# A change to a kernel

A Trainium2 kernel in raw Bass. Each change is traced through the code before it is run; then its result is given, and at the end why.

## The inputs

From the reference program:

~~~python
kernel_name = 'mk_macaron_d2_jaxref_r8_8a33c1'
~~~

The reference program's inputs, by name, type and shape:

~~~text
L0_attn_x: float32 [4, 512, 128]
L0_attn_in_proj_w: float32 [512, 128]
L0_attn_conv_w: float32 [256, 1, 4]
L0_attn_conv_b: float32 [256]
L0_attn_x_proj_w: float32 [33, 256]
L0_attn_dt_proj_w: float32 [256, 1]
L0_attn_dt_proj_b: float32 [256]
L0_attn_A_log: float32 [256, 16]
L0_attn_D: float32 [256]
L0_attn_out_proj_w: float32 [128, 256]
L0_ffn_w1_w: float32 [512, 128]
L0_ffn_w1_s: float32 [512]
L0_ffn_w2_w: float32 [512, 128]
L0_ffn_w2_s: float32 [512]
L0_ffn_h1_w: float32 [512, 512]
L0_ffn_h1_s: float32 [512]
L0_ffn_h2_w: float32 [512, 512]
L0_ffn_h2_s: float32 [512]
L0_ffn_w3_w: float32 [128, 512]
L0_ffn_w3_s: float32 [128]
L1_attn_Wq: float32 [128, 1024]
L1_attn_bq: float32 [1024]
L1_attn_Wkv: float32 [128, 256]
L1_attn_bkv: float32 [256]
L1_attn_Wo: float32 [1024, 128]
L1_ffn_gate_w: float32 [64, 128]
L1_ffn_gate_bias: float32 [64]
L1_ffn_Wg: float32 [64, 88, 128]
L1_ffn_Wu: float32 [64, 88, 128]
L1_ffn_Wd: float32 [64, 128, 88]
L1_ffn_Sg: float32 [176, 128]
L1_ffn_Su: float32 [176, 128]
L1_ffn_Sd: float32 [128, 176]
~~~

## The kernel

This version passes the check below. Parts that the changes do not touch are left out, as marked.

~~~python
from contextlib import ExitStack
import numpy as np
import concourse.bass as bass
from concourse import mybir
P = 128
T = 512
NB = 4
NT = T * NB
HID = 512
HC = HID // P
DS = 16
MC = 2
HEADS = 8
E, I = 64, 88
# ... lines 15 to 17 left out
NTT = NT // P
# ... lines 19 to 27 left out
C_CONV, C_CB, C_DTW, C_DTB, C_D = 17, 25, 27, 29, 31
C_ALOG, C_BQ, C_BK, C_EPS = 33, 65, 73, 74
NCOL = 75
R_GB, R_BV, NROW = 0, 64, 192
# ... lines 32 to 36 left out
def program(nc, d):
    ctx = ExitStack()
    with ctx:
# ... lines 40 to 45 left out
        xn_hi = sb("xn_hi", [P, NT], F32R)
        xn_lo = sb("xn_lo", [P, NT], F32R)
        ln_c = sb("ln_c", [P, NT])
        ln_t = sb("ln_t", [P, NT])
        cols = sb("cols", [P, NCOL])
# ... lines 51 to 53 left out
        rstd = sb("rstd", [P, NTT])
# ... lines 55 to 91 left out
        with ExitStack() as layer:
# ... lines 93 to 95 left out
            pt_hi, pt_lo = lb("pt_hi", [P, 3, T], F32R), lb("pt_lo", [P, 3, T], F32R)
# ... lines 97 to 108 left out
            with ExitStack() as s:
# ... lines 110 to 114 left out
                eh, el = fb("eh", [P, 4, 3, P], F32R), fb("el", [P, 4, 3, P], F32R)
# ... lines 116 to 121 left out
            with ExitStack() as s:
# ... lines 123 to 125 left out
                o_hi, o_lo = fb("o_hi", [P, 2, T], F32R), fb("o_lo", [P, 2, T], F32R)
                o32 = fb("o32", [P, T])
# ... lines 128 to 130 left out
                q32 = fb("q32", [P, 2, T])
                q_hi, q_lo = fb("q_hi", [P, 2, T], F32R), fb("q_lo", [P, 2, T], F32R)
        ps = ctx.enter_context(nc.psum_tensor("ps", [P, 8, T], F32))
# ... lines 134 to 150 left out
                return self.sems[name], self.base[name] + n
        def group(tag, counts, runs):
            sems = {n: sem(f"{tag}_{n}") for n in counts}
            primed.extend(sems.values())
            return [Signals(sems, {n: 1 + k * c for n, c in counts.items()}) for k in range(runs)]
        primed, primed_all, primed_first = [], sem("primed_all"), sem("primed_first")
        TILES = 4 + 2 * CH
        ROUTE_STEPS = 24
        LN = group("ln", dict.fromkeys("mean centred squared var dev inv spread normed xn_hi xn_lo".split(), NB), 6)
        LN4A = LN[4]
        LN5A = LN4B = Signals(LN4A.sems, {n: base + 2 for n, base in LN4A.base.items()})
        LN5B = Signals(LN4A.sems, {n: base + 4 for n, base in LN4A.base.items()})
        F1, F2 = group("ffn", {"gate": 4 * NB, "up": 4 * NB, "silu": 4 * NB, "hidden": 4 * NB, "mid": 8 * NB, "gelu": 8 * NB,
                               "hid_hi": 12 * NB, "hid_lo": 12 * NB, "out": NB, "x_new": NB}, 2)
        first_primed = len(primed)
        R1, R2 = group("route", {"small_in": 32, "small_hi": 2, "small_lo": 2, "logits": NB, "scores": NB, "route": ROUTE_STEPS * NB,
                                 "rw_t": NB, "rwt": NB, "rw_out0": 16, "rw_out1": 16}, 2)
        E1A, E1B, E2A, E2B = group("moe", {"wg_hi": CH, "wg_lo": CH, "wd_hi": CH, "wd_lo": CH, "x_new": 2}
                                   | {f"raw_in{c}": 16 * (CH // 4) for c in range(4)} | {f"rw_in{c}": 48 * (CH // 4) for c in range(4)}
                                   | dict.fromkeys("gate up silu gated weighted h_hi h_lo down".split(), TILES), 4)
        M, = group("mix", dict.fromkeys((
            "raw_in taps_in w_hi w_lo cw cw_hi cw_lo dt_w sel_set x_even x_odd conv zproj xc_raw sz_raw xc sz xs_hi xs_lo "
            "bcproj dtproj bc_hi bc_lo v vabs e ln dt du b_spread c_spread da db h c_copy hc y_sum ylin "
# ... lines 174 to 180 stand in the diff
        def start_phase(eng, k):
            eng.wait_ge(phase_end, 4 * k)
        def cut(b):
            return slice(b * T, (b + 1) * T)
# ... lines 185 to 190 left out
        def split_lo(eng, lo, full, hi):
            return eng.tensor_tensor(lo, full, hi.bitcast(F32), ALU.subtract)
        def spin(pe, bank, n):
            for _ in range(n):
                pe.matmul(ps[:, bank, 0:P], mean_w[:, :], mean_w[:, :], start=True, stop=True, skip_group_check=True)
        loads = []
        def load_table(act, function):
            act.activation(unused[:, len(loads):len(loads) + 1], cols[:, C_EPS:C_EPS + 1], function)
            loads.append(function)
        def spread_rstd(pe, L, b, bank):
            pe.wait_ge(*L("inv", b + 1))
            for t in range(4):
                r = rstd[:, 4 * b + t:4 * b + t + 1]
                last = pe.transpose(ps[:, bank, t * P:(t + 1) * P], r.broadcast_to([P, P]), ident)
            last.then_inc(L["spread"], 1)
        def ln_pe(pe, L, between=lambda b: None, arrive=lambda b: None):
            def mean(b):
                arrive(b)
                pe.matmul(ps[:, b, :], mean_w[:, :], x[:, cut(b)], start=True, stop=True).then_inc(L["mean"], 1)
            def var(b):
                pe.wait_ge(*L("squared", b + 1))
# ... lines 212 to 214 left out
                last.then_inc(L["var"], 1)
            def spread(b):
                spread_rstd(pe, L, b, 4 + b)
            mean(0)
            mean(1)
            var(0)
            mean(2)
            var(1)
            spread(0)
            mean(3)
            var(2)
            spread(1)
            between(0)
            var(3)
            spread(2)
            between(1)
            spread(3)
        def banks_free(pe, L):
            pe.wait_ge(*L("centred", NB))
            pe.wait_ge(*L("normed", NB))
        def ln_dve(dve, L, between=lambda step: None):
            def centre(b):
                dve.wait_ge(*L("mean", b + 1))
                dve.tensor_tensor(ln_c[:, cut(b)], x[:, cut(b)], ps[:, b, :], ALU.subtract).then_inc(L["centred"], 1)
            def inverse(b):
                r = rstd[:, 4 * b:4 * b + 4]
                dve.wait_ge(*L("dev", b + 1))
                dve.reciprocal(r, r).then_inc(L["inv"], 1)
            def normalise(b):
                dve.wait_ge(*L("spread", b + 1))
                dve.tensor_tensor(ln_c[:, cut(b)], ln_c[:, cut(b)], ps[:, 4 + b, :], ALU.mult).then_inc(L["normed"], 1)
# ... lines 246 to 261 left out
        def ln_act(act, L, between=lambda step: None):
            load_table(act, ACT.Sqrt)
            def square(b):
                act.wait_ge(*L("centred", b + 1))
                act.activation(ln_t[:, cut(b)], ln_c[:, cut(b)], ACT.Square).then_inc(L["squared"], 1)
            def deviation(b):
                act.wait_ge(*L("var", b + 1))
                act.activation(rstd[:, 4 * b:4 * b + 4], ps[:, 4 + b, 0:4], ACT.Sqrt, bias=cols[:, C_EPS:C_EPS + 1]).then_inc(L["dev"], 1)
            def high(b):
                act.wait_ge(*L("normed", b + 1))
                split_hi(act, xn_hi[:, cut(b)], ln_c[:, cut(b)]).then_inc(L["xn_hi"], 1)
# ... lines 273 to 287 left out
        def ln_pool(pool, L):
            for b in range(NB):
                pool.wait_ge(*L("xn_hi", b + 1))
                split_lo(pool, xn_lo[:, cut(b)], ln_c[:, cut(b)], xn_hi[:, cut(b)]).then_inc(L["xn_lo"], 1)
        MEAN_BANK, VAR_BANK, SPREAD_BANK = 4, 6, 7
        def one_mean(pe, L, b, bank=MEAN_BANK):
            pe.matmul(ps[:, bank, :], mean_w[:, :], x[:, cut(b)], start=True, stop=True).then_inc(L["mean"], 1)
        def one_var(pe, L, b, bank=VAR_BANK):
            pe.wait_ge(*L("squared", b + 1))
# ... lines 297 to 299 left out
            last.then_inc(L["var"], 1)
        def one_spread(pe, L, b, bank=SPREAD_BANK):
            spread_rstd(pe, L, b, bank)
        def one_centre(dve, L, b, bank=MEAN_BANK):
            dve.wait_ge(*L("mean", b + 1))
            dve.tensor_tensor(ln_c[:, cut(b)], x[:, cut(b)], ps[:, bank, :], ALU.subtract).then_inc(L["centred"], 1)
        def one_inverse(dve, L, b):
            r = rstd[:, 4 * b:4 * b + 4]
            dve.wait_ge(*L("dev", b + 1))
            dve.reciprocal(r, r).then_inc(L["inv"], 1)
        def one_normalise(dve, L, b, bank=SPREAD_BANK):
            dve.wait_ge(*L("spread", b + 1))
            dve.tensor_tensor(ln_c[:, cut(b)], ln_c[:, cut(b)], ps[:, bank, :], ALU.mult).then_inc(L["normed"], 1)
        def one_square(act, L, b):
            act.wait_ge(*L("centred", b + 1))
            act.activation(ln_t[:, cut(b)], ln_c[:, cut(b)], ACT.Square).then_inc(L["squared"], 1)
        def one_deviation(act, L, b, bank=VAR_BANK):
            act.wait_ge(*L("var", b + 1))
            act.activation(rstd[:, 4 * b:4 * b + 4], ps[:, bank, 0:4], ACT.Sqrt, bias=cols[:, C_EPS:C_EPS + 1]).then_inc(L["dev"], 1)
        def one_high(act, L, b):
            act.wait_ge(*L("normed", b + 1))
            act.wait_ge(primed_all, 1)
            split_hi(act, xn_hi[:, cut(b)], ln_c[:, cut(b)]).then_inc(L["xn_hi"], 1)
        def one_low(pool, L, b):
            pool.wait_ge(*L("xn_hi", b + 1))
            split_lo(pool, xn_lo[:, cut(b)], ln_c[:, cut(b)], xn_hi[:, cut(b)]).then_inc(L["xn_lo"], 1)
        LAST = NB - 1
        def route_logits(pe, R, L, b, bank):
            pe.wait_ge(*R1("small_lo", 1))
            pe.wait_ge(*L("xn_lo", b + 1))
# ... lines 330 to 360 left out
        def route_find(dve, b, k):
            one = [v.unsqueeze(2) for v in r_k]
            total = r_k[3][:, 0:4]
            if k == 1:
                bias = rows[:, R_GB:R_GB + E].unsqueeze(1).broadcast_to([P, 4, E])
# ... lines 366 to 427 left out
        def ffn_pe(pe, S, L, N, R):
            def gate(b, o):
                g = slice(W_G + o * P, W_G + (o + 1) * P)
                mm3(pe, ps[:, o, :], wh[:, g], wl[:, g], xn_hi[:, cut(b)], xn_lo[:, cut(b)], True, True).then_inc(S["gate"], 1)
            def first_gates(step):
                if step == 0:
                    pe.wait_ge(*L("centred", NB))
                    pe.wait_ge(*L("xn_lo", 1))
# ... lines 436 to 439 left out
            def block_(i):
                for o in range(HC):
                    u = slice(W_U + o * P, W_U + (o + 1) * P)
                    if i and o == 3:
                        pe.wait_ge(*S("x_new", i))
# ... lines 445 to 447 left out
                    mm3(pe, ps[:, 4 + o, :], wh[:, u], wl[:, u], xn_hi[:, cut(i)], xn_lo[:, cut(i)], True, True).then_inc(S["up"], 1)
                for layer_, (w0, bank) in enumerate(((W_H1, 0), (W_H2, 4))):
                    if S is F1 and layer_ == 1:
                        pe.wait_ge(w_lo[2], 2)
                    for k in range(HC):
# ... lines 453 to 463 left out
                        for o in range(HC):
                            if layer_ == 0 and k == 0:
                                pe.wait_ge(*S("silu", 4 * i + o + 1))
                            if i and layer_ == 1 and k == 0 and o == 3:
                                pe.wait_ge(*N("normed", i))
                            if R and i == 0 and layer_ == 1 and k == 0 and o == 3:
                                pe.wait_ge(*L("normed", NB))
# ... lines 471 to 475 left out
                for k in range(HC):
# ... lines 477 to 479 left out
                    if i + 1 < NB and k < HC - 1:
                        if k == 0:
                            pe.wait_ge(*L("xn_lo", i + 2))
# ... lines 483 to 495 left out
            else:
                pe.wait_ge(*L("xn_lo", 1))
# ... lines 498 to 501 left out
        def ffn_act(act, S, N, R, L):
            def block_(i):
                if R and i == 1:
                    moe_act(act, R)
                for o in range(HC):
                    act.wait_ge(*S("gate", 4 * i + o + 1))
                    act.activation(f_s[:, o, :], ps[:, o, :], ACT.Silu, scale=cols[:, C_W1 + o:C_W1 + o + 1]).then_inc(S["silu"], 1)
# ... lines 509 to 513 left out
                for layer_, (c0, bank) in enumerate(((C_H1, 0), (C_H2, 4))):
                    for o in range(HC):
                        act.wait_ge(*S("mid", 8 * i + 4 * layer_ + o + 1))
                        act.wait_ge(*S("hid_lo", 12 * i + 4 * layer_ + o + 1))
                        act.activation(f_h[:, o, :], ps[:, bank + o, :], ACT.Gelu, scale=cols[:, c0 + o:c0 + o + 1]).then_inc(S["gelu"], 1)
# ... lines 519 to 530 left out
        def weights_low(eng, k, part, parts):
            n = (FFN_CUTS[k + 1] - FFN_CUTS[k]) // parts
            w = slice(FFN_CUTS[k] + part * n, FFN_CUTS[k] + (part + 1) * n)
            split_lo(eng, wl[:, w], w_raw[:, w], wh[:, w]).then_inc(w_lo[k], 1)
# ... lines 535 to 538 left out
        def ffn_dve(dve, S, N, R, L):
            def split(i, layer_, o):
                q = 4 * layer_ + o
                dve.tensor_copy(hid_hi[:, layer_, o, :], f_h[:, o, :]).then_inc(S["hid_hi"], 1)
                dve.wait_ge(*S("hid_hi", 12 * i + q + 1))
                split_lo(dve, hid_lo[:, layer_, o, :], f_h[:, o, :], hid_hi[:, layer_, o, :]).then_inc(S["hid_lo"], 1)
            def block_(i):
                for o in range(HC):
                    dve.wait_ge(*S("up", 4 * i + o + 1))
                    dve.wait_ge(*S("silu", 4 * i + o + 1))
# ... lines 549 to 573 left out
                dve.scalar_tensor_tensor(x[:, cut(i)], ps[:, 3, :], w3_half[:, :], x[:, cut(i)], ALU.mult, ALU.add).then_inc(S["x_new"], 1)
            for i in range(NB):
                block_(i)
        def ffn_pool(pool, N, R, L, between=lambda b: None):
# ... lines 578 to 611 left out
        def early_centre(dve, L, b):
            dve.wait_ge(*L("mean", b + 1))
            dve.tensor_tensor(normed_early(b)[0], x[:, cut(b)], ps[:, FREE_BANK, :], ALU.subtract).then_inc(L["centred"], 1)
        def early_inverse(dve, L, b):
            r = rstd[:, 4 * b:4 * b + 4]
            dve.wait_ge(*L("dev", b + 1))
            dve.reciprocal(r, r).then_inc(L["inv"], 1)
        def early_normalise(dve, L, b):
            dve.wait_ge(*L("spread", b + 1))
            dve.tensor_tensor(normed_early(b)[0], normed_early(b)[0], ps[:, FREE_BANK, :], ALU.mult).then_inc(L["normed"], 1)
        def early_square(act, L, b):
            act.wait_ge(*L("centred", b + 1))
            act.activation(normed_early(b)[1], normed_early(b)[0], ACT.Square).then_inc(L["squared"], 1)
        def early_deviation(act, L, b):
            act.wait_ge(*L("var", NB - 1))
            act.activation(rstd[:, 4 * b:4 * b + 4], ps[:, FREE_BANK, 4 * b:4 * b + 4], ACT.Sqrt, bias=cols[:, C_EPS:C_EPS + 1]).then_inc(L["dev"], 1)
        def early_high(act, L, b):
            act.wait_ge(*L("normed", b + 1))
            split_hi(act, xn_hi[:, cut(b)], normed_early(b)[0]).then_inc(L["xn_hi"], 1)
        def early_low(pool, L, b):
            pool.wait_ge(*L("xn_hi", b + 1))
            split_lo(pool, xn_lo[:, cut(b)], normed_early(b)[0], xn_hi[:, cut(b)]).then_inc(L["xn_lo"], 1)
        def mix_pe(pe, L, N):
# ... lines 635 to 643 left out
            def z_proj(i, m, bank):
                w = slice(M_IN + (MC + m) * P, M_IN + (MC + m + 1) * P)
                mm3(pe, ps[:, bank, :], mh[:, w], ml[:, w], xn_hi[:, cut(i)], xn_lo[:, cut(i)], True, True).then_inc(M["zproj"], 1)
# ... lines 647 to 672 left out
            pe.wait_ge(*L("normed", NB))
# ... lines 674 to 690 left out
            def ahead(i, q):
                if i == NB - 1:
# ... lines 693 to 695 left out
                    if q == 4:
                        pe.wait_ge(*N("centred", 1))
                        early_mean(pe, N, 1)
                    if q == 13:
                        pe.wait_ge(*M("x_new", NB - 1))
# ... lines 701 to 703 left out
                    if q in (22, 25, 28):
                        b = (q - 22) // 3
                        if b:
                            pe.wait_ge(*N("normed", b))
# ... lines 708 to 722 left out
                if i + 2 < NB:
                    if q == 21:
                        pe.wait_ge(*M("v", 2 * i + 4))
                        pe.wait_ge(*L("xn_lo", i + 3))
# ... lines 727 to 755 left out
            def finish(i, q):
                if q == 0 and i == NB - 1:
                    total(i, ITEMS - 1)
                if q == 10:
# ... lines 760 to 763 left out
                    elif i + 1 < NB:
                        pe.wait_ge(*N("centred", 2))
                    else:
                        pe.wait_ge(*N("normed", NB - 1))
# ... lines 768 to 774 left out
            pe.wait_ge(*L("normed", NB))
# ... lines 776 to 784 left out
        def mix_act(act, L, N):
            def conv_bias(m):
                return cols[:, C_CB + m:C_CB + m + 1]
            def x_raw(i, m, bank):
                act.wait_ge(*M("x_even", 2 * i + m + 1))
                after(act, "ylin", 2 * (i - 2))
                act.activation(xc[:, i % 3, m, :], ps[:, bank, :], ACT.Identity, bias=conv_bias(m)).then_inc(M["xc_raw"], 1)
# ... lines 792 to 810 left out
            def step_raw(i, bank):
                act.wait_ge(*M("dtproj", i + 1))
                after(act, "da", 32 * (i - 1))
                for m in range(MC):
                    act.activation(dt[:, i % 2, m, :], ps[:, bank, :], ACT.Identity, scale=cols[:, C_DTW + m:C_DTW + m + 1],
                                   bias=cols[:, C_DTB + m:C_DTB + m + 1]).then_inc(M["v"], 1)
# ... lines 817 to 820 left out
            def softplus_exp(i):
                act.wait_ge(*M("vabs", i + 1))
                act.activation(du[:, i % 2, :, :], du[:, i % 2, :, :], ACT.Exp, scale=-1.0).then_inc(M["e"], 1)
            def softplus_ln(i):
                act.wait_ge(*M("e", i + 1))
                act.activation(du[:, i % 2, :, :], du[:, i % 2, :, :], ACT.Ln, bias=1.0).then_inc(M["ln"], 1)
# ... lines 827 to 840 left out
            act.activation(neg_a[:, :], cols[:, C_ALOG:C_ALOG + MC * DS], ACT.Exp).then_inc(M["aexp"], 1)
# ... lines 842 to 889 left out
            def finish(i, q):
                if q == 0 and i == NB - 1:
                    early_high(act, N, NB - 2)
                if q == 9:
                    after(act, "out", i)
                    for m in range(MC):
                        act.wait_ge(*M("gated", 2 * i + m + 1))
                        split_hi(act, g_hi[:, m, :], m_y[:, m, :]).then_inc(M["g_hi"], 1)
            scan_items(item, ahead, finish)
        def mix_dve(dve, L, N):
# ... lines 900 to 909 left out
            def bc_low(i, bank):
                dve.wait_ge(*M("bc_hi", i + 1))
                split_lo(dve, bc[2 * DS:4 * DS, cut(i)], ps[0:2 * DS, bank, :], bc[0:2 * DS, cut(i)]).then_inc(M["bc_lo"], 1)
            def softplus_end(i):
                dve.wait_ge(*M("ln", i + 1))
# ... lines 915 to 923 left out
            for m in range(MC):
                split_lo(dve, xs_lo[:, m, :], xc[:, 0, m, :], xs_hi[:, m, :]).then_inc(M["xs_lo"], 1)
# ... lines 926 to 966 left out
            def finish(i, q):
# ... lines 968 to 972 left out
                if q == 2 and i == NB - 1:
                    dve.wait_ge(*M("sz", 2 * i + 2))
                    for m in range(MC):
                        dve.wait_ge(*M("ylin", 2 * i + m + 1))
                        dve.tensor_tensor(m_y[:, m, :], m_y[:, m, :], sz[:, i % 3, m, :], ALU.mult).then_inc(M["gated"], 1)
                if q == 5 and i == NB - 1:
                    for m in range(MC):
                        dve.wait_ge(*M("g_hi", 2 * i + m + 1))
                        split_lo(dve, g_lo[:, m, :], m_y[:, m, :], g_hi[:, m, :]).then_inc(M["g_lo"], 1)
                if q == 12:
                    dve.wait_ge(*M("out", i + 1))
                    dve.tensor_tensor(x[:, cut(i)], x[:, cut(i)], ps[:, FREE_BANK, :], ALU.add).then_inc(M["x_new"], 1)
            input_term(0, 0)
            scan_items(item, ahead, finish)
        def mix_pool(pool, N):
# ... lines 988 to 996 left out
            def x_low(i, m):
                pool.wait_ge(*M("xs_hi", i + 1))
                split_lo(pool, xs_lo[:, m, :], xc[:, i % 3, m, :], xs_hi[:, m, :]).then_inc(M["xs_lo"], 1)
# ... lines 1000 to 1004 left out
            def finish(i, q):
                if i < NB - 1:
                    if q in (2, 3):
# ... lines 1008 to 1010 left out
                        pool.tensor_tensor(m_y[:, m, :], m_y[:, m, :], sz[:, i % 3, m, :], ALU.mult).then_inc(M["gated"], 1)
                    if q in (6, 7):
                        m = q - 6
                        pool.wait_ge(*M("g_hi", 2 * i + m + 1))
                        split_lo(pool, g_lo[:, m, :], m_y[:, m, :], g_hi[:, m, :]).then_inc(M["g_lo"], 1)
# ... lines 1016 to 1018 left out
        SHARED, PER, AHEAD, SLOTS = 2, 8, 3, 4
        ROUNDS = CH // SLOTS
        ORDERED = tuple((j // 2, j % 2) for j in range(PER))
        CLOSING = tuple((j % 4, j // 4) for j in range(PER))
        PREPARED = (E1B, E2A)
        FREE_BANKS = (2, 3)
        def in_round(i, j):
# ... lines 1026 to 1039 stand in the diff
            c, b = k % 2, k // 2
            g = slice(S_G + c * I, S_G + (c + 1) * I)
            u = slice(S_U + c * I, S_U + (c + 1) * I)
            gate_up(pe, S, half, shared_tile(k), sh[:, g], sl[:, g], sh[:, u], sl[:, u], b, I)
        def moe_pe(pe, S, half, R, L, ahead, N):
            first, second = ahead or (None, None)
            def down(t, dh, dl, b, buf, start, stop, rows_):
                pe.wait_ge(*S("h_lo", t + 1))
                if isinstance(t, int) and t == 0:
                    pe.wait_ge(*S("silu", 2))
                mm3(pe, ps[:, b, :], dh, dl, e_hi[0:rows_, buf, :], e_lo[0:rows_, buf, :], start, stop).then_inc(S["down"], 1)
# ... lines 1051 to 1054 left out
            def expert_gate_up(i, j, tiles=ORDERED):
                c, b = tiles[j]
                if b == 0:
                    pe.wait_ge(*S("wg_lo", SLOTS * i + c + 1))
                gate_up(pe, S, half, in_round(i, j), eh[:, c, 1, :], el[:, c, 1, :], eh[:, c, 2, :], el[:, c, 2, :], b, P)
            def expert_down(i, j, tiles=ORDERED):
                c, b = tiles[j]
                if b == 0:
                    pe.wait_ge(*S("wd_lo", SLOTS * i + c + 1))
                down(in_round(i, j), eh[:, c, 0, :], el[:, c, 0, :], b, (j + SHARED) % 4, isinstance(i, int) and (i, j) == (0, 1),
                     tiles is CLOSING and (c, b) == (3, 0), P)
            def beside(t):
# ... lines 1067 to 1074 stand in the diff
                if t == 8:
                    one_var(pe, L[0], second, 3)
                if t == 13 and first in L[1]:
                    one_spread(pe, L[0], first, 2)
                if t == 15:
                    one_spread(pe, L[0], second, 3)
                if t == 21 and first in L[1]:
                    pe.wait_ge(*L[0]("normed", first + 1))
                    route_logits(pe, R, L[0], first, 2)
                if t == 23:
                    pe.wait_ge(*L[0]("normed", second + 1))
# ... lines 1086 to 1088 left out
                    route_turn(pe, R, first, 2)
                if t == 79:
                    pe.wait_ge(*R("scores", second + 1))
                    route_turn(pe, R, second, 3)
            if S not in PREPARED:
# ... lines 1094 to 1100 stand in the diff
                beside(t)
            def round_(i, then=ORDERED):
                for j in range(PER):
                    k = j + AHEAD
                    expert_gate_up(i + k // PER, k % PER, then if k >= PER else ORDERED)
                    expert_down(i, j)
                    if isinstance(i, int):
                        beside(in_round(i, j))
# ... lines 1109 to 1117 left out
            for j in range(PER + 2):
                if N and j == 6:
                    one_var(pe, N, begin, 2)
                if j + AHEAD < PER:
                    expert_gate_up(ROUNDS - 1, j + AHEAD, CLOSING)
                elif j + AHEAD < PER + 2:
                    shared_gate_up(pe, S, half, j + AHEAD - PER + 2)
                if N and j == 4:
                    pe.wait_ge(*S("x_new", 1))
                    pe.wait_ge(*R("rwt", second + 1))
                    one_mean(pe, N, begin, 2)
                if N and j == 6:
                    one_spread(pe, N, begin, 3)
# ... lines 1131 to 1146 left out
        def attention_low(dve, k):
            part = slice(k * (NA // ATT_PARTS), (k + 1) * (NA // ATT_PARTS))
            dve.wait_ge(a_hi, k + 1)
            split_lo(dve, al[:, part], a_raw[:, part], ah[:, part]).then_inc(a_lo, 1)
        def gate_up_high(act, S, i, c):
            act.wait_ge(*S(f"raw_in{c}", 16 * i + 16))
            if not (isinstance(i, int) and i == 0):
                act.wait_ge(*S("up", in_round(i - 1, 2 * c + 2)))
            act.activation(eh[:, c, 1:3, :], e_raw[:, c, 1:3, :], ACT.Identity).then_inc(S["wg_hi"], 1)
        def down_high(act, S, i, c):
            if not (isinstance(i, int) and i == 0):
                act.wait_ge(*S("down", in_round(i - 1, 2 * c + 2)))
            act.activation(eh[:, c, 0, :], e_raw[:, c, 0, :], ACT.Identity).then_inc(S["wd_hi"], 1)
        def moe_act_tiles(act, S, half, R, L, ahead, N):
            first, second = ahead or (None, None)
            def silu(t, buf, rows_):
# ... lines 1163 to 1169 stand in the diff
                if not (isinstance(t, int) and t < 4):
                    act.wait_ge(*S("down", t - 3))
                split_hi(act, e_hi[0:rows_, buf, :], e_h[0:rows_, buf, :]).then_inc(S["h_hi"], 1)
            def beside(t):
                if first is None:
# ... lines 1175 to 1179 left out
                if t == 10:
                    if first in L[1]:
                        one_deviation(act, L[0], first, 2)
                    one_deviation(act, L[0], second, 3)
                    load_table(act, ACT.Silu)
# ... lines 1185 to 1188 left out
                if t == 26:
# ... lines 1190 to 1192 left out
                    load_table(act, ACT.Silu)
# ... lines 1194 to 1199 left out
            if S not in PREPARED:
                gate_up_high(act, S, 0, 0)
            silu(0, 0, I)
            for t in range(SHARED):
                silu(t + 1, (t + 1) % 4, I if t + 1 < SHARED else P)
                high(t, t, I)
                if S not in PREPARED:
# ... lines 1207 to 1214 left out
            def round_(i):
                for j in range(PER):
                    t = in_round(i, j)
                    silu(t + 1, (j + SHARED + 1) % 4, P)
# ... lines 1219 to 1249 left out
        def moe_pool(pool, R):
            pool.wait_ge(*R("small_hi", 1))
            split_lo(pool, sl[:, :], s_raw[:, :], sh[:, :]).then_inc(R["small_lo"], 1)
            pool.wait_ge(*R("small_hi", 2))
            split_lo(pool, sd_l[:, :, :], sd_raw[:, :, :], sd_h[:, :, :]).then_inc(R["small_lo"], 1)
        def gate_up_low(pool, S, i, c):
            pool.wait_ge(*S("wg_hi", SLOTS * i + c + 1))
            split_lo(pool, el[:, c, 1:3, :], e_raw[:, c, 1:3, :], eh[:, c, 1:3, :]).then_inc(S["wg_lo"], 1)
        def down_low(pool, S, i, c):
            pool.wait_ge(*S("wd_hi", SLOTS * i + c + 1))
            split_lo(pool, el[:, c, 0, :], e_raw[:, c, 0, :], eh[:, c, 0, :]).then_inc(S["wd_lo"], 1)
        def moe_pool_tiles(pool, S, half, R, L, ahead, N):
            first, second = ahead or (None, None)
            def low(t, buf, rows_):
                pool.wait_ge(*S("h_hi", t + 1))
                split_lo(pool, e_lo[0:rows_, buf, :], e_h[0:rows_, buf, :], e_hi[0:rows_, buf, :]).then_inc(S["h_lo"], 1)
# ... lines 1266 to 1272 left out
            if S not in PREPARED:
                gate_up_low(pool, S, 0, 0)
            for t in range(SHARED):
                low(t, t, I)
                if S not in PREPARED:
# ... lines 1278 to 1280 left out
            def round_(i, last=False):
                for j in range(PER):
# ... lines 1283 to 1286 left out
                    low(in_round(i, j), (j + SHARED) % 4, P)
# ... lines 1288 to 1297 left out
                    if isinstance(i, int) and not last:
                        beside(in_round(i, j))
# ... lines 1300 to 1306 left out
            low(TILES - 2, (TILES - 2) % 4, I)
            if N:
                one_low(pool, N, 2 * half)
            low(TILES - 1, (TILES - 1) % 4, I)
# ... lines 1311 to 1317 stand in the diff
                    dve.wait_ge(*S("h_lo", t - 3))
                dve.tensor_tensor(e_h[0:I, buf, :], e_s[0:I, buf, :], ps[0:I, bank, :], ALU.mult).then_inc(S["gated"], 1)
                if t:
                    dve.wait_ge(*S("weighted", t))
                dve.sem_inc(S["weighted"], 1)
            def tile(i, j, tiles=ORDERED):
                c, b = tiles[j]
                t, buf, bank = in_round(i, j), (j + SHARED) % 4, 6 + j % 2
                dve.wait_ge(*S("up", t + 1))
                dve.wait_ge(*S("silu", t + 1))
                dve.wait_ge(*S("weighted", t - 1))
                dve.tensor_tensor(ps[:, bank, :], e_s[:, buf, :], ps[:, 5, :], ALU.mult).then_inc(S["gated"], 1)
                dve.wait_ge(*S("gated", t + 1))
# ... lines 1331 to 1333 left out
                dve.tensor_tensor(e_h[:, buf, :], ps[:, bank, :], rwb[:, c, cut(b)], ALU.mult).then_inc(S["weighted"], 1)
            def beside(t):
# ... lines 1336 to 1345 left out
                if t == 16 and first in L[1]:
                    one_normalise(dve, L[0], first, 2)
                if t == 18:
                    one_normalise(dve, L[0], second, 3)
# ... lines 1350 to 1358 left out
                if R is R1 and t == 79:
                    dve.tensor_scalar(k_add[:, :], const[:, K_PE:K_PE + T], cols[:, C_BK:C_BK + 1], -SCALE,
# ... lines 1361 to 1364 left out
            def round_(i):
                for j in range(PER):
                    tile(i, j)
                    if isinstance(i, int):
# ... lines 1369 to 1388 left out
        def moe_x_new(dve, S, half, b):
            blk = cut(2 * half + b)
            dve.wait_ge(*S("down", (in_round(ROUNDS - 1, 3) + 1, TILES)[b]))
            dve.scalar_tensor_tensor(x[:, blk], ps[:, b, :], 0.5, x[:, blk], ALU.mult, ALU.add).then_inc(S["x_new"], 1)
# ... lines 1393 to 1406 left out
        def moe_load(sp, S, half, layer_, R, ahead):
            for ch in range(SLOTS, CH):
                sp.wait_ge(*S("wg_lo", ch - SLOTS + 1))
# ... lines 1410 to 1418 left out
        def moe_load_first(sp, S, half, R, before):
            if before:
                sp.wait_ge(*before("wg_lo", CH))
# ... lines 1422 to 1450 left out
        def pt_psum(unit):
            (kb, *_), _, n, _ = PT_UNITS[unit]
            bank, lo = PT_AT[kb]
            return ps[:, bank, lo:lo + n]
        def att_pe_begin(pe, S, L, half):
# ... lines 1456 to 1458 left out
            pe.wait_ge(*S("silu", TILES))
            pe.wait_ge(*L("xn_lo", begin + 1))
            mm3(pe, ps[:, 4, :], ah[:, k], al[:, k], xn_hi[:, blk], xn_lo[:, blk], True, True).then_inc(A["kp"], 1)
            v_products(pe, begin, v)
            pe.wait_ge(*S("gated", TILES))
            mm3(pe, ps[:, 5, :], ah[:, q], al[:, q], xn_hi[:, blk], xn_lo[:, blk], True, True).then_inc(A["qp"], 1)
        def v_products(pe, i, w):
            for t in range(4):
                out = ps[:, 0, t * P:(t + 1) * P]
                tt = slice(i * T + t * P, i * T + (t + 1) * P)
                pe.matmul(out, xn_hi[:, tt], ah[:, w], start=True, stop=False, skip_group_check=True)
                pe.matmul(out, xn_hi[:, tt], al[:, w], start=False, stop=False, skip_group_check=True)
                last = pe.matmul(out, xn_lo[:, tt], ah[:, w], start=False, stop=True, skip_group_check=True)
            last.then_inc(A["vp"], 1)
        def att_pe(pe, S, L, half, then, k):
            begin = 2 * half
            def k_proj(i, blk):
                pe.wait_ge(*A("q32", 8 * i - 2))
                pe.wait_ge(*L("xn_lo", i + 1))
                w = slice(A_K, A_K + P)
                mm3(pe, ps[:, 5, :], ah[:, w], al[:, w], xn_hi[:, blk], xn_lo[:, blk], True, True).then_inc(A["kp"], 1)
            def v_proj(i):
                pe.wait_ge(*A("p", 32 * i - 3))
                v_products(pe, i, slice(A_V, A_V + P))
            def q_proj(i, blk, h):
                if h == 0:
# ... lines 1485 to 1490 stand in the diff
                g = 8 * i + h
                if h == 0:
                    pe.wait_ge(*A("k_lo", i + 1))
                    pe.wait_ge(*A("v32", i + 1))
                pe.wait_ge(*A("q_lo", g + 1))
                for k, r in enumerate(ORDER):
                    if not first and r != 0:
                        pe.wait_ge(*A("p", 4 * g - 4 + {3: 1, 2: 3, 1: 4}[r]))
                        if r == 1:
                            pe.wait_ge(*A("pt_lo", 3 * g - 2))
# ... lines 1501 to 1509 left out
            def turn(i, h):
                g = 8 * i + h
                pe.wait_ge(*A("p", 4 * g + 4))
                pe.wait_ge(*A("pt_lo", 3 * g))
                for tiles, _, _, need in PT_UNITS:
                    pe.wait_ge(*A("pn", 4 * g + need))
# ... lines 1516 to 1518 left out
                    last.then_inc(A["pt"], 1)
            def values(i, h):
# ... lines 1521 to 1523 left out
                pe.wait_ge(*A("o32", g))
                pe.wait_ge(*A("pt_lo", 3 * g + 3))
                for kb in range(4):
                    part, lo = PT_PART[kb]
                    n = T - kb * P
                    last = mm3(pe, ps[:, 6, kb * P:T], v_hi[:, kb, :], v_lo[:, kb, :], pt_hi[:, part, lo:lo + n],
                               pt_lo[:, part, lo:lo + n], kb == 0, kb == 3)
                last.then_inc(A["o"], 1)
            def out_proj(i, h):
# ... lines 1533 to 1539 stand in the diff
            def heads(i, last):
                for h in range(HEADS):
                    if h:
                        score(i, h)
                        values(i, h - 1)
                    if h < HEADS - 2:
                        q_proj(i, cut(i), h + 2)
                    elif h == HEADS - 2 and not last:
                        k_proj(i + 1, cut(i + 1))
                    elif not last:
                        q_proj(i + 1, cut(i + 1), 0)
# ... lines 1551 to 1570 stand in the diff
            pe.wait_ge(*A("mask", 2))
            score(begin, 0, True)
            one_var(pe, L, begin + 1, 7)
            start_phase(pe, k)
            heads(begin, False)
            heads(begin + 1, True)
        def att_act(act, L, half, then, k):
# ... lines 1578 to 1586 left out
            def q_high(i, h, first=False):
                g = 8 * i + h
                act.wait_ge(*A("q32", g + 1))
                if not first:
                    act.wait_ge(*A("s", 3 * g - 3))
                split_hi(act, q_hi[:, h % 2, :], q32[:, h % 2, :]).then_inc(A["q_hi"], 1)
            def probs(i, h):
                g = 8 * i + h
                act.wait_ge(*A("pt", 3 * g))
                for k, r in enumerate(ORDER):
                    act.wait_ge(*A("min", 4 * g + (1, 3, 3, 4)[k]))
                    act.activation(p32[:, r, 0:P * (r + 1)], scores_at(r), ACT.Exp, scale=-1.0, bias=st[:, h % 2, 0, r:r + 1],
                                   accum_out=st[:, h % 2, 1, r:r + 1]).then_inc(A["p"], 1)
            def output(i, h):
                g = 8 * i + h
                act.wait_ge(*A("o", g + 1))
                act.wait_ge(*A("o_lo", g))
                act.activation(o32[:, :], ps[:, 6, :], ACT.Identity).then_inc(A["o32"], 1)
                act.wait_ge(*A("o32", g + 1))
                act.wait_ge(*A("y", max(g - 1, 0) if isinstance(g, int) else (g - 1 if h else g)))
                split_hi(act, o_hi[:, h % 2, :], o32[:, :]).then_inc(A["o_hi"], 1)
            def heads(i, last):
                for h in range(HEADS):
# ... lines 1610 to 1612 left out
                    for unit, (_, part, n, _) in enumerate(PT_UNITS):
                        act.wait_ge(*A("pt", 3 * (8 * i + h) + unit + 1))
                        act.wait_ge(*A("o", 8 * i + h))
                        act.activation(pt_hi[:, part, 0:n], pt_psum(unit), ACT.Identity).then_inc(A["pt_hi"], 1)
                    if h < HEADS - 2:
                        q_high(i, h + 2)
# ... lines 1619 to 1625 stand in the diff
                    if last and h in (4, 5):
                        down_high(act, then, 0, h - 4)
                output(i, HEADS - 1)
                if not last:
                    v_high(i + 1)
                    q_high(i + 1, 1)
                    probs(i + 1, 0)
            load_table(act, ACT.Exp)
            k_high(begin)
            q_high(begin, 0, True)
            start_phase(act, k)
            v_high(begin)
# ... lines 1638 to 1645 stand in the diff
        def att_dve(dve, S, L, half, k):
            begin = 2 * half
            pe_t = const[:, K_PE:K_PE + T]
            dve.wait_ge(*A("k_add", 1))
            def k_full(i, bank=5):
# ... lines 1651 to 1658 left out
            def q_full(i, h, first=False):
# ... lines 1660 to 1663 left out
                dve.scalar_tensor_tensor(q32[:, h % 2, :], ps[:, 5, :], cols[:, C_BQ + h:C_BQ + h + 1], pe_t,
                                         ALU.add, ALU.add).then_inc(A["q32"], 1)
# ... lines 1666 to 1669 left out
            def normalise(i, h):
                g = 8 * i + h
                for half, tiles in enumerate(((3, 2), (0, 1))):
                    lo = min(tiles)
                    dve.wait_ge(*A("p", 4 * g + 2 * half + 2))
                    dve.reciprocal(st[:, h % 2, 2, lo:lo + 2], st[:, h % 2, 1, lo:lo + 2]).then_inc(A["inv"], 1)
                    dve.wait_ge(*A("inv", 2 * g + half + 1))
                    for r in tiles:
                        n = P * (r + 1)
                        dve.tensor_scalar(p32[:, r, 0:n], p32[:, r, 0:n], st[:, h % 2, 2, r:r + 1], None, ALU.mult).then_inc(A["pn"], 1)
            def heads(i, last):
                blk = cut(i)
# ... lines 1682 to 1687 stand in the diff
                    elif h == HEADS - 2 and not last:
                        k_full(i + 1)
                    elif not last:
                        q_full(i + 1, 0)
                    for unit, (_, part, n, _) in enumerate(PT_UNITS):
                        dve.wait_ge(*A("pt_hi", 3 * (8 * i + h) + unit + 1))
# ... lines 1694 to 1705 stand in the diff
            v_full(begin)
            q_full(begin, 0, True)
            moe_x_new(dve, S, half, 1)
            q_full(begin, 1, True)
            one_centre(dve, L, begin + 1, 7)
# ... lines 1711 to 1714 left out
        def att_pool(pool, L, half, then, k):
            begin = 2 * half
            def k_low(i):
                pool.wait_ge(*A("k_hi", i + 1))
                split_lo(pool, k_lo[:, :], kv32[:, 0, :], k_hi[:, :]).then_inc(A["k_lo"], 1)
            def v_low(i):
                pool.wait_ge(*A("v_hi", i + 1))
                split_lo(pool, v_lo[:, :, :].rearrange("p t n -> p (t n)"), kv32[:, 1, :],
                         v_hi[:, :, :].rearrange("p t n -> p (t n)")).then_inc(A["v_lo"], 1)
            def q_low(i, h):
                pool.wait_ge(*A("q_hi", 8 * i + h + 1))
                split_lo(pool, q_lo[:, h % 2, :], q32[:, h % 2, :], q_hi[:, h % 2, :]).then_inc(A["q_lo"], 1)
            def o_low(i, h):
                pool.wait_ge(*A("o_hi", 8 * i + h + 1))
                split_lo(pool, o_lo[:, h % 2, :], o32[:, :], o_hi[:, h % 2, :]).then_inc(A["o_lo"], 1)
            def heads(i, last):
                for h in range(HEADS):
                    if h:
                        o_low(i, h - 1)
                    if h < HEADS - 2:
                        q_low(i, h + 2)
# ... lines 1736 to 1749 stand in the diff
            q_low(begin, 0)
            start_phase(pool, k)
            v_low(begin)
            q_low(begin, 1)
# ... lines 1754 to 1756 left out
        def _(sp):
            sp.dma_start(x[:, 0:T], d["x"][:, 0:T]).then_inc(x_in0, 16)
            sp.dma_start(cols[:, :], d["cols"]).then_inc(loaded, 16)
# ... lines 1760 to 1782 left out
            for b in range(2):
                sp.wait_ge(*E2A("x_new", b + 1))
                sp.dma_start(d["out"][:, cut(b)], x[:, cut(b)]).then_inc(stored, 16)
            moe_load(sp, E2B, 1, 1, R2, None)
            for b in range(2):
                sp.wait_ge(*E2B("x_new", b + 1))
# ... lines 1789 to 1791 left out
        def _(pe):
# ... lines 1793 to 1795 left out
            ffn_pe(pe, F1, LN[0], LN[1], None)
            end_phase(pe)
            start_phase(pe, 1)
            mix_pe(pe, LN[1], LN[2])
# ... lines 1800 to 1821 left out
        def _(act):
# ... lines 1823 to 1860 left out
        def _(dve):
# ... lines 1862 to 1864 left out
            dve.tensor_scalar(w3_half[:, :], cols[:, C_W3:C_W3 + 1], 0.5, None, ALU.mult).then_inc(ones_set, 1)
            dve.memset(cols[:, C_EPS:C_EPS + 1], EPS).then_inc(ones_set, 1)
# ... lines 1867 to 1898 left out
        def _(pool):
# ... lines 1900 to 1913 left out
            split_lo(pool, ml[:, :], m_raw[:, 0:NM], mh[:, :]).then_inc(M["w_lo"], 1)
            def tap_weights(part):
# ... lines 1916 to 1921 left out
                if part == 1:
                    pool.wait_ge(*F1("hid_lo", 28))
                    pool.wait_ge(*M("cw_hi", 1))
                    split_lo(pool, cwl[:, :, :], taps_w, cwh[:, :, :]).then_inc(M["cw_lo"], 1)
# ... lines 1926 to 2004 left out
~~~

## The check

Each version is built for the chip and then run in the instruction-level simulator with its race detector on. The run must end, and the outputs must be finite and agree with the reference within bounds. A version can fail by a data race, a semaphore race, a deadlock, NaN or inf, wrong values, a read of memory that it has not written, or a refusal by the build. The simulator fills memory that was never written with NaN and refuses most reads of bytes that still belong to an earlier tile.

## Change 1, to the kernel above

~~~diff
--- before.py
+++ after.py
@@ -174,7 +174,7 @@
             "gated g_hi g_lo out x_new aexp bc_zero").split(), 0), 1)
         A, = group("att", dict.fromkeys((
             "mask k_add kp vp k32 k_hi k_lo v32 v_hi v_lo qp q32 q_hi q_lo s "
-            "min p inv pn pt pt_hi pt_lo o o32 o_hi o_lo y x_new").split(), 0), 1)
+            "min p inv pn pt pt_hi pt_lo o o32 o_hi o_lo y x_new var_kept").split(), 0), 1)
         block = ctx.enter_context(nc.Block())
         def end_phase(eng):
             eng.drain().then_inc(phase_end, 1)
@@ -1026,14 +1026,19 @@
             return PER * i + SHARED + j
         def shared_tile(k):
             return k if k < SHARED else TILES - 4 + k
+        def gate_banks(S, t):
+            if isinstance(t, int) and t < 2 and S in PREPARED:
+                return 2 * t, 2 * t + 1
+            return (0, 1) if isinstance(t, int) and t == 1 else (4, 5)
         def gate_up(pe, S, half, t, gh, gl, uh, ul, b, rows_):
             blk = cut(2 * half + b)
-            g, u = (0, 1) if isinstance(t, int) and t == 1 else (4, 5)
-            if not (isinstance(t, int) and t < 2):
-                done = 1 if isinstance(t, int) and t == 2 else t
+            g, u = gate_banks(S, t)
+            taken = not isinstance(t, int) or t >= (3 if S in PREPARED else 2)
+            done = 1 if isinstance(t, int) and t == 2 else t
+            if taken:
                 pe.wait_ge(*S("silu", done))
             mm3(pe, ps[0:rows_, g, :], gh, gl, xn_hi[:, blk], xn_lo[:, blk], True, True).then_inc(S["gate"], 1)
-            if not (isinstance(t, int) and t < 2):
+            if taken:
                 pe.wait_ge(*S("gated", done))
             mm3(pe, ps[0:rows_, u, :], uh, ul, xn_hi[:, blk], xn_lo[:, blk], True, True).then_inc(S["up"], 1)
         def shared_gate_up(pe, S, half, k):
@@ -1067,8 +1072,10 @@
                 if first is None:
                     return
                 if t == 1 and first in L[1]:
+                    pe.wait_ge(*S("silu", 2))
                     one_mean(pe, L[0], first, 2)
                 if t == 2:
+                    pe.wait_ge(*S("gated", 2))
                     one_mean(pe, L[0], second, 3)
                 if t == 6 and first in L[1]:
                     one_var(pe, L[0], first, 2)
@@ -1094,7 +1101,7 @@
                 pe.wait_ge(*R1("small_lo", 2))
                 shared_gate_up(pe, S, half, 0)
                 shared_gate_up(pe, S, half, 1)
-            expert_gate_up(0, 0)
+                expert_gate_up(0, 0)
             for t in range(SHARED):
                 expert_gate_up(0, t + 1)
                 shared_down(t)
@@ -1163,7 +1170,7 @@
                 act.wait_ge(*S("gate", t + 1))
                 if not (isinstance(t, int) and t < 4):
                     act.wait_ge(*S("gated", t - 3))
-                bank = 0 if isinstance(t, int) and t == 1 else 4
+                bank, _ = gate_banks(S, t)
                 act.activation(e_s[0:rows_, buf, :], ps[0:rows_, bank, :], ACT.Silu).then_inc(S["silu"], 1)
             def high(t, buf, rows_):
                 act.wait_ge(*S("gated" if rows_ == I else "weighted", t + 1))
@@ -1311,7 +1318,7 @@
         def moe_dve(dve, S, half, R, L, ahead, N):
             first, second = ahead or (None, None)
             def shared_gate(t):
-                bank, buf = 1 if t == 1 else 5, t % 4
+                bank, buf = gate_banks(S, t)[1], t % 4
                 dve.wait_ge(*S("up", t + 1))
                 dve.wait_ge(*S("silu", t + 1))
                 if t >= 4:
@@ -1485,6 +1492,8 @@
                     pe.wait_ge(*A("k32", i + 1))
                 else:
                     pe.wait_ge(*A("q32", 8 * i + h))
+                if h == 7:
+                    pe.wait_ge(*L("normed", begin + 2))
                 w = slice(A_Q + h * P, A_Q + (h + 1) * P)
                 mm3(pe, ps[:, 5, :], ah[:, w], al[:, w], xn_hi[:, blk], xn_lo[:, blk], True, True).then_inc(A["qp"], 1)
             def score(i, h, first=False):
@@ -1533,7 +1542,7 @@
                 pe.wait_ge(*A("o_lo", 8 * i + h + 1))
                 if h == 0:
                     pe.wait_ge(*A("x_new", i))
-                    pe.wait_ge(*L("normed", begin + 2))
+                    pe.wait_ge(*A("var_kept", half + 1))
                 w = slice(A_O + h * P, A_O + (h + 1) * P)
                 mm3(pe, ps[:, 7, :], ah[:, w], al[:, w], o_hi[:, h % 2, :], o_lo[:, h % 2, :], h == 0, h == HEADS - 1)\
                     .then_inc(A["y"], 1)
@@ -1551,20 +1560,24 @@
                     if h >= 2:
                         out_proj(i, h - 2)
                     turn(i, h)
-                    if i == begin and h == 0:
-                        one_spread(pe, L, begin + 1, 7)
+                    if i == begin and h == 4:
+                        pe.wait_ge(*A("q32", 8 * i + h + 3))
+                        one_spread(pe, L, begin + 1, 5)
                 if not last:
                     v_proj(i + 1)
+                else:
+                    shared_gate_up(pe, then, 1 - half, 0)
                 out_proj(i, HEADS - 2)
                 values(i, HEADS - 1)
                 if not last:
                     q_proj(i + 1, cut(i + 1), 1)
                     score(i + 1, 0)
                 else:
-                    shared_gate_up(pe, then, 1 - half, 0)
+                    shared_gate_up(pe, then, 1 - half, 1)
                 out_proj(i, HEADS - 1)
                 if last:
-                    shared_gate_up(pe, then, 1 - half, 1)
+                    pe.wait_ge(*then("wg_lo", 1))
+                    gate_up(pe, then, 1 - half, in_round(0, 0), eh[:, 0, 1, :], el[:, 0, 1, :], eh[:, 0, 2, :], el[:, 0, 2, :], 0, P)
             q_proj(begin, cut(begin), 1)
             pe.wait_ge(*S("x_new", 2))
             one_mean(pe, L, begin + 1, 7)
@@ -1619,7 +1632,12 @@
                     elif h == HEADS - 1 and not last:
                         k_high(i + 1)
                         q_high(i + 1, 0)
-                    if i == begin and h == 0:
+                    if i == begin and h == 3:
+                        r = rstd[:, 4 * i + 4:4 * i + 8]
+                        act.wait_ge(*A("var_kept", half + 1))
+                        act.activation(r, r, ACT.Sqrt, bias=cols[:, C_EPS:C_EPS + 1]).then_inc(L["dev"], 1)
+                        load_table(act, ACT.Exp)
+                    if i == begin and h == 5:
                         one_high(act, L, begin + 1)
                     if last and h < 4:
                         gate_up_high(act, then, 0, h)
@@ -1638,8 +1656,6 @@
             q_high(begin, 1, True)
             one_square(act, L, begin + 1)
             probs(begin, 0)
-            one_deviation(act, L, begin + 1, 7)
-            load_table(act, ACT.Exp)
             heads(begin, False)
             heads(begin + 1, True)
             load_table(act, ACT.Silu)
@@ -1682,6 +1698,9 @@
                 for h in range(HEADS):
                     normalise(i, h)
                     if i == begin and h == 0:
+                        dve.wait_ge(*L("var", i + 2))
+                        dve.tensor_copy(rstd[:, 4 * i + 4:4 * i + 8], ps[:, 7, 0:4]).then_inc(A["var_kept"], 1)
+                    if i == begin and h == 4:
                         one_inverse(dve, L, begin + 1)
                     if h < HEADS - 2:
                         q_full(i, h + 2)
@@ -1694,12 +1713,16 @@
                         split_lo(dve, pt_lo[:, part, 0:n], pt_psum(unit), pt_hi[:, part, 0:n]).then_inc(A["pt_lo"], 1)
                         if h + 1 < HEADS and unit:
                             minima(i, h + 1, ORDER[0:1] if unit == 1 else ORDER[1:])
-                    if i == begin and h == 0:
-                        one_normalise(dve, L, begin + 1, 7)
+                    if i == begin and h == 4:
+                        one_normalise(dve, L, begin + 1, 5)
                 if not last:
                     v_full(i + 1)
                     q_full(i + 1, 1)
                     minima(i + 1, 0)
+                else:
+                    dve.wait_ge(*A("o_hi", 8 * i + HEADS))
+                    dve.wait_ge(*A("y", 8 * i + HEADS - 2))
+                    split_lo(dve, o_lo[:, 1, :], o32[:, :], o_hi[:, 1, :]).then_inc(A["o_lo"], 1)
                 dve.wait_ge(*A("y", 8 * i + 8))
                 dve.tensor_tensor(x[:, blk], x[:, blk], ps[:, 7, :], ALU.add).then_inc(A["x_new"], 1)
             k_full(begin, 4)
@@ -1736,14 +1759,14 @@
                     elif h == HEADS - 1 and not last:
                         k_low(i + 1)
                         q_low(i + 1, 0)
-                    if i == begin and h == 0:
+                    if i == begin and h == 5:
                         one_low(pool, L, begin + 1)
                     if last and h < 3:
                         gate_up_low(pool, then, 0, h)
                     if last and h in (5, 6):
                         down_low(pool, then, 0, h - 5)
-                o_low(i, HEADS - 1)
                 if not last:
+                    o_low(i, HEADS - 1)
                     v_low(i + 1)
                     q_low(i + 1, 1)
             k_low(begin)
~~~

### Trace

1. The diff, hunk by hunk.
 - `var_kept` joins the `A` group.
 - `gate_banks(S, t)`: prepared runs use banks (0,1) for t=0 and (2,3) for t=1, then (4,5). Other runs keep (0,1) for t=1 and (4,5) elsewhere. `taken` starts at t=3 for prepared runs.
 - `beside`: waits on `silu` 2 and `gated` 2 before the means in banks 2 and 3.
 - `expert_gate_up(0, 0)` moves under `if S not in PREPARED`.
 - Act `silu` and DVE `shared_gate` take their bank from `gate_banks`.
 - `q_proj` with h=7 waits on `normed`. `out_proj` with h=0 waits on `var_kept` instead of `normed`.
 - PE `heads`: the spread goes to h=4 and bank 5; shared tiles 0 and 1 and expert tile 0 are issued at the end.
 - Act: the deviation becomes an in-place Sqrt on `rstd` at h=3, and `one_high` moves to h=5.
 - DVE: copy of `ps[:, 7, 0:4]` to `rstd` at h=0, inverse and normalise at h=4, and the last `o_lo` split.
 - Pool: `one_low` at h=5; the last `o_low` is removed.

2. The new semaphore. `group` gives base 1 and puts every sem into `primed`, so `A("var_kept", half + 1)` waits for 2 with half 0 and 3 with half 1. One increment comes per attention half (`i == begin and h == 0`). The printed groups hold 10+10+10+21+45+28 = 124 semaphores, and the Trainium skill's overview gives 256 per core; those outside the groups are not all printed, but one more is small growth. The counts agree.

3. Variance through bank 7. PE issues `one_mean(…, 7)`; DVE's `one_centre` reads it; Act squares; PE's `one_var` waits on `squared` and writes bank 7. DVE waits `L("var", i + 2)` with i=begin, which is b+1 for b=begin+1, and copies four columns to `rstd[:, 4*i+4:4*i+8]`, the columns of b=begin+1. `out_proj(begin, 0)` is the next bank 7 writer, at h=2, and waits `var_kept`. PE and DVE therefore never meet in bank 7. Could the copy overwrite live `rstd` data? The earlier user of those columns ended with a normalise on DVE after `spread`, so the read is finished.

4. Deviation and inverse. Act waits `var_kept`, takes Sqrt in place with the same EPS bias and increments `dev`. DVE's `one_inverse` waits `dev` b+1 and increments `inv`; the spread waits `inv`. The in-place operation is elementwise over four columns. `load_table` calls keep their number, one Exp moved, so `unused` needs no more columns. Closed by `act.wait_ge(*A("var_kept", half + 1))`.

5. Spread in bank 5 at h=4, half 0: PE has issued `q_proj(6)`, then `turn(4)`, then waits `q32` for 0+4+3 = 7. Head 6's `q_full` is the seventh, so bank 5 has been read. DVE multiplies from bank 5 at the end of its h=4. The next writer of bank 5 is `q_proj(7)` at PE's h=5, waiting `q32` 7 and `L("normed", begin + 2)`. No bank conflict.

6. Does that make a cycle? DVE at h=4: `normalise(4)`, `one_inverse`, `q_full(6)`, PT units with minima of head 5, then `one_normalise`. `one_inverse` needs Act's h=3 work, which follows `q_high(5)` and needs only DVE's h=3 `q_full(5)`. PE's spread waits `q32` 7 and `inv`, both before DVE's PT units. The minima need `score(5)`, which PE issues after the spread and before `q_proj(7)`. `values(4)` needs `pt_lo`, which precedes `one_normalise`. Only then does PE wait on `normed`. No cycle.

7. `one_high` on Act at h=5 waits `normed` from DVE's h=4; Act's `q_high(7)` just before it needs DVE's h=5 `q_full(7)`, which comes after the normalise. Pool's `one_low` follows `xn_hi`. First reader is `k_proj(begin+1)` at PE's h=6, with `L("xn_lo", i + 1)`. `k_proj` waits only `q32` 8i-2, yet `values(5)` ahead of it waits `pt_lo` of head 5, which DVE issues after `q_full(7)`; VectorE's queue is strict FIFO by the Trainium skill's PSUM page. The data and bank are ordered.

8. Banks 0 and 1 for prepared tile 0, after `turn(i, 7)` but before the `pt_lo` wait of `values(7)`. `turn` waits `p` 4g+4, so all probabilities of head 7 are out and every score is read. Is a PT tile in bank 0 or 1? Bank 0: `v_proj(i + 1)` writes it at the same point of the non-last block without a `pt_lo` wait, so it holds none. Bank 1: the definitions `scores_at` and `PT_AT` are left out. Only score r=1 waits on `pt_lo` (3g-2), so one score bank is shared with a PT unit and the banks of r=3 and of r=2/r=0 are not. Whether bank 1 is the latter is not printed. No printed line shows a conflict.

9. Tile 1 goes to banks 2 and 3 after `values(7)`, which waited all three `pt_lo` of head 7; tile 2 goes to 4 and 5 later. Bank 5's last q was read, since `score(7)` waits `q_lo`. Tile 2 is `in_round(0, 0)` = 2, with `taken` false as banks 4 and 5 were not used by tiles 0 and 1. Its weights wait `then("wg_lo", 1)`, and Pool issues that at h=0 of the last block, ahead of anything it waits for from the end. Arguments match `expert_gate_up(0, 0)`.

10. Tile 3 in the MoE: `taken`, done = 3, so `silu` 3 and `gated` 3 for the use of banks 4/5 by tile 2. In unprepared runs t=2 keeps done=1 (tile 0 in 4/5), t=3 done=3. `down` writes banks 0 and 1; for tile 0 `h_lo` 1 and `silu` 2 cover prepared tile 0's banks. In `beside`, bank 2 held tile 1's gate, freed by `silu` 2, and bank 3 its up, freed by `gated` 2. Both waits rest on tiles already issued. Act's `silu` and DVE's `shared_gate` use the same `gate_banks`, index 0 for Act and 1 for DVE.

11. The last `o_lo` on DVE. HEADS-1 = 7 has slot 1. The slot's last reader is `out_proj(5)`, counted as `y` 8i+6, and DVE waits `y` 8i+HEADS-2 = 8i+6. `o32` and `o_hi` are covered by `o_hi` 8i+8. Can DVE's increment pass for Pool's 8i+7th? Act's `output(i, 7)` waits `A("o_lo", g)` with g=8i+7 before producing `o_hi` 8i+8, so Pool's increment is first. Pool's next increment, in the following half, waits an `o_hi` that Act makes only after `o_lo` 8i+8. No semaphore race. PE's `out_proj(7)` needs DVE's split; DVE's split needs only `out_proj(5)` and `values(7)`, both earlier on PE. `x_new` waits `y` 8i+8 after it. No deadlock.

12. Operand legality: DVE copies PSUM to SBUF in fp32, Act reads and writes SBUF, Pool touches no PSUM. The `split_lo` to an F32R output on DVE has the same form as `pt_lo`.

13. No fault is found. The riskiest new access is shared tile 0 written to banks 0 and 1 before the PT units of head 7 are read. `pe.wait_ge(*A("p", 4 * g + 4))` in `turn` closes the score side; the bank of r=2/r=0 stays unprinted. The bank 5 spread is closed by the `q32` and `normed` waits. The forecast is a pass.

Verdict before the run: it passes the check (chance of passing: 82 in 100).

### Result

The version passed the check. It also gave the right result on a Trainium2 chip.

## Why change 1 passed

A near version deadlocked:

~~~text
DeadlockException: Deadlock detected!
simulate(): machine quiescent with 35 timeline(s) still parked — deadlock:
  core 0 I-11796: parked on SemWait { wait: SyncWait { sync_type: semaphore, id: 237, ant_name: Some("att_pt"), wait_mode: sem_ge_imm, wait_value: Some(8), wait_reg: None }, receive_overhead_ns: 4 }
  core 0 I-16902: parked on SemWait { wait: SyncWait { sync_type: semaphore, id: 238, ant_name: Some("att_pt_hi"), wait_mode: sem_ge_imm, wait_value: Some(8), wait_reg: None }, receive_overhead_ns: 7 }
[cut]
~~~

From that version to this one:

~~~diff
--- before.py
+++ after.py
@@ -157,5 +157,5 @@
         TILES = 4 + 2 * CH
         ROUTE_STEPS = 24
-        LN = group("ln", dict.fromkeys("mean centred squared var kept dev inv spread normed xn_hi xn_lo".split(), NB), 6)
+        LN = group("ln", dict.fromkeys("mean centred squared var dev inv spread normed xn_hi xn_lo".split(), NB), 6)
         LN4A = LN[4]
         LN5A = LN4B = Signals(LN4A.sems, {n: base + 2 for n, base in LN4A.base.items()})
@@ -175,5 +175,5 @@
         A, = group("att", dict.fromkeys((
             "mask k_add kp vp k32 k_hi k_lo v32 v_hi v_lo qp q32 q_hi q_lo s "
-            "min p inv pn pt pt_hi pt_lo o o32 o_hi o_lo y x_new").split(), 0), 1)
+            "min p inv pn pt pt_hi pt_lo o o32 o_hi o_lo y x_new var_kept").split(), 0), 1)
         block = ctx.enter_context(nc.Block())
         def end_phase(eng):
@@ -1543,5 +1543,5 @@
                 if h == 0:
                     pe.wait_ge(*A("x_new", i))
-                    pe.wait_ge(*L("kept", begin + 2))
+                    pe.wait_ge(*A("var_kept", half + 1))
                 w = slice(A_O + h * P, A_O + (h + 1) * P)
                 mm3(pe, ps[:, 7, :], ah[:, w], al[:, w], o_hi[:, h % 2, :], o_lo[:, h % 2, :], h == 0, h == HEADS - 1)\
@@ -1635,5 +1635,5 @@
                     if i == begin and h == 3:
                         r = rstd[:, 4 * i + 4:4 * i + 8]
-                        act.wait_ge(*L("kept", i + 2))
+                        act.wait_ge(*A("var_kept", half + 1))
                         act.activation(r, r, ACT.Sqrt, bias=cols[:, C_EPS:C_EPS + 1]).then_inc(L["dev"], 1)
                         load_table(act, ACT.Exp)
@@ -1700,5 +1700,5 @@
                     if i == begin and h == 0:
                         dve.wait_ge(*L("var", i + 2))
-                        dve.tensor_copy(rstd[:, 4 * i + 4:4 * i + 8], ps[:, 7, 0:4]).then_inc(L["kept"], 1)
+                        dve.tensor_copy(rstd[:, 4 * i + 4:4 * i + 8], ps[:, 7, 0:4]).then_inc(A["var_kept"], 1)
                     if i == begin and h == 4:
                         one_inverse(dve, L, begin + 1)
~~~

The change could most easily have broken at the new count. `out_proj` with h=0 and Act's in-place Sqrt both wait for the copy out of bank 7, which DVE does once per attention half. `A("var_kept", half + 1)` counts exactly that: base 1 plus 1 or 2, so 2 and then 3. The two increments supply them.

The near version counted the same copy in `LN` as `L("kept", begin + 2)`. `group` gives LN run k the base 1 + 4k, as if all four blocks incremented, while only block begin+1 does. In half 0 the wait is at least 1 + 2 = 3, and the semaphore has at most 1 primed plus that one copy, 2. It cannot be met, whichever run L is.

The message fits. `out_proj(0, 0)` stands before `turn(0, 2)` on PE, so `pt` stops at 1 + 6 = 7. Act's head 2, unit 0 waits `pt` for 1 + 7 = 8, and DVE waits `pt_hi` for 8: both values are printed. PE's own park is in the cut part, so PE at `kept` is likely. The rule, that a wait must be reachable by the increments made, comes from the code.

The trace in hindsight. The forecast was right. Step 2 decided it: base 1, one increment per half, waits of 2 and 3.
Two false steps. Step 6, "needs only DVE's h=3 `q_full(5)`": Act's Sqrt also waits `var_kept`, and Act first passes head 3's `pt` waits, hence PE's `turn(3)`; all come earlier, so no cycle follows.
Step 11, "needs only `out_proj(5)` and `values(7)`": the split also waits `o_hi` 8i+8, which takes Act's `output(i, 7)` and Pool's `o_lo` 8i+7; again no cycle.
Step 8 rests on the left-out `PT_AT` and `scores_at`, and on inferring bank 0 from `v_proj`. The pass settles bank 1 for the simulated schedule; the chip result was right too.

To carry over. When a one-off event gets its own semaphore in a group with per-run bases, check that the base step equals the increments really made, and that each wait value is reachable from them.
